# A change to a kernel

A Trainium2 kernel in raw Bass. Each change is traced through the code before it is run; then its result is given, and at the end why.

## The inputs

From the reference program:

~~~python
kernel_name = 'mk_flamingo_gated_d1_seqx_r2_4541a5'
~~~

The reference program's inputs, by name, type and shape:

~~~text
x: float32 [32, 224, 512]
ctx_768: float32 [32, 750, 384]
mask_BxS_bk0: bool [32, 224]
g_xattn: float32 [1]
g_ffn: float32 [1]
L0_xattn_Wq: float32 [512, 512]
L0_xattn_Wkv: float32 [1024, 384]
L0_ffn_w1: float32 [2048, 512]
L0_ffn_b1: float32 [2048]
L0_ffn_w2: float32 [512, 2048]
L0_ffn_b2: float32 [512]
~~~

## The kernel

This version passes the check below. Parts that the changes do not touch are left out, as marked.

~~~python
from contextlib import ExitStack
import concourse.bass as bass
from concourse import mybir
F32, F32R = mybir.dt.float32, mybir.dt.float32r
BF16, F16 = mybir.dt.bfloat16, mybir.dt.float16
I32, U8 = mybir.dt.int32, mybir.dt.uint8
ALU = mybir.AluOpType
ACT = mybir.ActivationFunctionType
AX = mybir.AxisListType
LN_EPS = 1e-5
RMS_EPS = 1e-5
CLIP = 1e-5
# ... lines 13 to 16 left out
def gated_cross_attention_bit_ffn(nc, x, ctx_t, mask_row, mask_col, g_xattn, g_ffn,
                                  wq_t, wkv_t, w1_t, b1, w2_t, b2, out):
    B, S, D = x.shape
    C, M = ctx_t.shape[1], ctx_t.shape[2]
    F = w1_t.shape[1]
    H = 16
    HD = D // H
    SCALE = HD ** -0.5
    DC, CC, FC = D // 128, C // 128, F // 128
    NBLK = 4
    R = S // NBLK
    HPG = 128 // HD
    NG = H // HPG
# ... lines 30 to 32 left out
    RP = 2 * RM
    MJ = 6
    MC = M // MJ
    MH = MJ // 2
    BANK = 512
# ... lines 38 to 40 left out
    ROWS = B * S
    NT = ROWS // 128
    PT = S // 2
    RING = 8
    FU = F // 2
    WP = F // 2
# ... lines 47 to 51 left out
    with outer:
        def sem(name):
            return outer.enter_context(nc.semaphore(name))
        def allocator(stack):
            return lambda name, shape, dt=F32: stack.enter_context(nc.sbuf_tensor(name, shape, dt))
        attn_d = nc.dram_tensor("attn_rows", [ROWS, D], F32, kind="Internal").ap()
        vmean_d = nc.dram_tensor("vmean_rows", [B, D], F32, kind="Internal").ap()
        x1_d = nc.dram_tensor("x1_rows", [ROWS, D + 1], F32, kind="Internal").ap()
        xq_d = nc.dram_tensor("xq_rows", [ROWS, D], BF16, kind="Internal").ap()
# ... lines 61 to 64 left out
        psum = outer.enter_context(nc.psum_tensor("psum", [128, 8, BANK], F32))
        banks = psum[:].rearrange("p a b -> p (a b)")
        sb = allocator(outer)
        gates = sb("gates", [128, 2])
        ident = sb("ident", [128, 128])
# ... lines 70 to 76 left out
        gelu_in, bias_out, y_out = sb("gelu_in", [128, 1]), sb("bias_out", [128, 1]), sb("y_out", [128, 1])
# ... lines 78 to 80 left out
        f_x, f_c = sb("f_x", [PT, 2, D + 1]), sb("f_c", [PT, 2, D])
        f_q = sb("f_q", [PT, 2, D], BF16)
        f_stats, f_mv = sb("f_stats", [PT, 2, 6]), sb("f_mv", [PT, 2, 2])
# ... lines 84 to 89 stand in the diff
        wkv_h, wkv_l = sb("wkv_h", [128, CC, 2 * D], F32R), sb("wkv_l", [128, CC, 2 * D], F32R)
        y = sb("y", [128, CC, M])
        y_h, y_l = sb("y_h", [128, 2, CC, M], F32R), sb("y_l", [128, 2, CC, M], F32R)
        projection.close()
        sb = allocator(outer)
        b1_row = sb("b1_row", [128, F])
        x1 = sb("x1", [128, RING, D + 1])
# ... lines 97 to 109 left out
        ones = sb("ones", [128, 128])
        w_part = sb("w_part", [128, WP])
        w_sums = sb("w_sums", [128, B])
        w_sum = sb("w_sum", [128, 2])
# ... lines 114 to 122 stand in the diff
        mcol = sb("mcol", [RP, B * NBLK])
        k_h, k_l = sb("k_h", [128, NG, M], F32R), sb("k_l", [128, NG, M], F32R)
# ... lines 125 to 136 left out
        prob = sb("prob", [RP, 2, M])
        prob_t = sb("prob_t", [MC, 2, 2, MJ, RP])
# ... lines 139 to 144 stand in the diff
        wq_raw = stage[:, at:at + DC * D].rearrange("p (c n) -> p c n", c=DC)
        at += DC * D
        wkv_raw = stage[:, at:at + CC * 2 * D].rearrange("p (c n) -> p c n", c=CC)
        ps_score = [banks[:, 2 * BANK * e:2 * BANK * e + M] for e in range(2)]
        ps_pt = [[psum[0:MC, 2 * e + hf, 0:MH * RP] for hf in range(2)] for e in range(2)]
        ps_proj = [psum[:, 4 + i, :] for i in range(2)]
        ps_xt = psum[:, 4, 0:DC * RP]
        ps_q = psum[:, 5, 0:NG * RP].rearrange("p (g n) -> p g n", g=NG)
        ps_o = psum[:, 6, 0:NG * RM].rearrange("p (g n) -> p g n", g=NG)
# ... lines 154 to 159 stand in the diff
        ps_ht = [halves[:, 4 + g, :] for g in range(2)]
        ps_y = psum[:, 6, :]
        ps_x = psum[:].bitcast(BF16)[:, 7, 0:DC * 128]
# ... lines 163 to 169 stand in the diff
        class Flow:
            def __init__(self, name):
# ... lines 172 to 178 left out
            def primed(self):
                return (self.k, self.kh, self.kl, self.v, self.va, self.vd, self.yh, self.yl, self.y, self.yfree, *self.st)
        main, aside = Flow("a"), Flow("s")
        a_mask, a_gin = sem("a_mask"), sem("a_gin")
        a_wq, a_wk, a_wv, a_w = sem("a_wq"), sem("a_wk"), sem("a_wv"), sem("a_w")
        a_mrow, a_live = sem("a_mrow"), sem("a_live")
        a_const, a_zero, a_head = sem("a_const"), sem("a_zero"), sem("a_head")
        a_gate, a_flag, a_mcol = sem("a_gate"), sem("a_flag"), sem("a_mcol")
        a_whi, a_wlo, a_wqs = sem("a_whi"), sem("a_wlo"), sem("a_wqs")
        a_y, a_yh, a_yl, a_yfree = main.y, main.yh, main.yl, main.yfree
        a_kl, a_va, a_vd = main.kl, main.va, main.vd
        a_wuse, a_wsum, a_wmm, a_wmean = sem("a_wuse"), sem("a_wsum"), sem("a_wmm"), sem("a_wmean")
        a_b2 = sem("a_b2")
        own_f = sem("own_f")
        own_ident, own_var, own_dve, own_w = sem("own_ident"), sem("own_var"), sem("own_dve"), sem("own_w")
        s_zero, s_done = sem("s_zero"), sem("s_done")
        c_st, c_end = sem("c_st"), [sem(f"c_end{i}") for i in range(2)]
        met_pe, met_pool, met_sp, met_slow = sem("met_pe"), sem("met_pool"), sem("met_sp"), sem("met_slow")
        class Path:
            def __init__(self, slot):
# ... lines 199 to 205 left out
                self.pt, self.pa, self.pd = sem(f"p{slot}_pt"), sem(f"p{slot}_pa"), sem(f"p{slot}_pd")
                self.o, self.oe = sem(f"p{slot}_o"), sem(f"p{slot}_oe")
                self.rows, self.on = sem(f"p{slot}_rows"), sem(f"p{slot}_on")
            def primed(self):
                return (self.x, self.st, self.mv, self.rstd, self.xn, self.xt, self.xe, self.q, self.qh, self.ql,
# ... lines 211 to 224 stand in the diff
                    first()
                    with self.eng.Fori(0, end) as b:
                        f = self.eng.value_load(kind[0:1, bass.ds(b, 1)])
                        with self.eng.If(f > 1):
                            work(b, self.eng.snap(self.n))
                            self.eng.reg_add(self.n, self.n, 1)
                        with self.eng.Else():
                            self.eng.sem_inc(met_slow, 1)
# ... lines 233 to 249 stand in the diff
            final()
        def loads_ahead(b):
            return not isinstance(b, int) or b + 2 < B
# ... lines 253 to 262 left out
        b_bias, b_b1 = sem("b_bias"), sem("b_b1")
# ... lines 264 to 272 left out
        def is_step(s, n):
            return isinstance(s, int) and s == n
        def is_early(s):
            return isinstance(s, int) and s < EARLY
        def run_steps(eng, step, first, end):
            for s in range(first, RING):
                step(s, s, 0)
            with eng.Fori(1, NT // RING - 1) as u:
                for j in range(RING):
                    step(eng.snap(u * RING + j), j, u)
            for s in range(NT - RING, end):
# ... lines 284 to 297 stand in the diff
                               ALU.mult, ALU.add).then_inc(own_f, 1)
            pool.wait_ge(own_f, 1)
            pool.tensor_scalar(f_c[:, h, :], f_x[:, h, 0:D], c[:, NEGM:NEGM + 1], 1.0, ALU.add, ALU.mult).then_inc(xc_done, 1)
            pool.wait_ge(own_f, 2)
            pool.tensor_tensor(c[:, FAC:FAC + 1], c[:, FVAR:FVAR + 1], half[0:PT, :], ALU.pow).then_inc(own_f, 1)
            pool.wait_ge(xc_done, n)
            pool.sem_inc(met_pool, 1)
# ... lines 305 to 314 stand in the diff
            pool.tensor_tensor(c[:, XINV:XINV + 1], clip, minus[0:PT, :], ALU.pow).then_inc(own_f, 1)
            pool.wait_ge(own_f, 2)
            pool.tensor_scalar(c[:, XS:XS + 1], c[:, XINV:XINV + 1], LEVELS, c[:, FAC:FAC + 1], ALU.mult, ALU.mult).then_inc(own_f, 1)
            pool.wait_ge(own_f, 3)
            pool.tensor_scalar(f_c[:, h, :], f_c[:, h, :], c[:, XS:XS + 1], ROUND, ALU.mult, ALU.add).then_inc(own_f, 1)
            pool.wait_ge(own_f, 4)
            pool.tensor_scalar(f_q[:, h, :], f_c[:, h, :], -ROUND, 1.0, ALU.add, ALU.mult).then_inc(out_done, 1)
            pool.sem_clear(own_f)
        with nc.Block() as block:
            @block.sync
            def _(sp):
# ... lines 326 to 331 left out
                    sp.dma_start(xa[RM:RM + R, :], rows(x_flat, b + 1, RB)).then_inc(last.x, 16)
                sp.dma_start(wq_raw, wq_t.rearrange("(c p) n -> p c n", p=128)).then_inc(a_wq, 16)
# ... lines 334 to 341 stand in the diff
                        sp.sem_inc(met_sp, 1)
                        sp.dma_start(y[:], ctx_t[bass.ds(b + 2, 1)].rearrange("a (c p) m -> p (a c) m", p=128)).then_inc(a_y, 16)
                    if j == 1 and more_pairs(t, 2):
                        sp.wait_ge(last.xt, t + 2 + ONE)
                        sp.sem_inc(met_sp, 1)
                        load_pair(2 * t + 4)
                def results(b):
                    sp.wait_ge(last.on, b + 1 + ONE)
# ... lines 350 to 359 stand in the diff
                        elif h == 0:
                            sp.dma_start(f_c[:, 0, :], vmean_d[bass.ds(b, 1), :].to_broadcast([PT, D])).then_inc(f.ld[0], 16)
                        else:
                            if whole:
                                sp.dma_start(f_c[0:R, 1, :], rows(attn_d, b, 2)).then_inc(f.ld[1], 16)
# ... lines 365 to 371 stand in the diff
                        sp.sem_inc(met_sp, 1)
                        sp.dma_start(rows(x1_to, b, 2 * h, 2), f_x[:, h, :]).then_inc(f.st[h], 16)
                        sp.dma_start(rows(xq_to, b, 2 * h, 2), f_q[:, h, :]).then_inc(f.st[h], 16)
                def stored(b):
                    sp.wait_ge(last.st, 32 * (b + 1) + ONE)
                    sp.sem_inc(met_sp, 1)
# ... lines 378 to 381 left out
                def w2_piece(b, t, j):
                    sp.wait_ge(a_wuse, b + ONE)
                    sp.sem_inc(met_sp, 1)
                    sp.dma_start(w_part[:].rearrange("p (c n) -> p c n", n=D),
                                 w2_t[bass.ds((2 * t + j) * 256, 256), :].rearrange("(c p) n -> p c n", p=128)).then_inc(a_w, 16)
# ... lines 387 to 405 left out
                def slow_finish(n):
                    for h in range(2):
                        sp.wait_ge(aside.st[h], n * 32 + ONE)
                        sp.sem_inc(met_sp, 1)
                    sp.sem_inc(s_done, 1)
                slow_sp = Slow(sp, "sp")
                slow_sp.each(B, slow_first, slow, slow_finish)
# ... lines 413 to 422 stand in the diff
                            sp.sem_inc(met_sp, 1)
                        sp.dma_start(xq[:, slot, :], xq_d[bass.ds(k * 128, 128), :]).then_inc(b_xq[slot], 16)
                        slot, n = ring_at(j, u, -2, RING)
                        if exists(k - RING):
                            sp.wait_ge(t_yo, k - RING + 1)
# ... lines 428 to 437 stand in the diff
                        sp.sem_inc(met_sp, 1)
                        sp.dma_start(out_flat[bass.ds(k * 128, 128), :], yo[:, (j - LAG - 2) % 2, :]).then_inc(b_st[(j - LAG - 2) % 2], 16)
                def copies(b, done):
                    sp.dma_start(rows(x1_d, b, 0, NBLK), rows(x1_s, b, 0, NBLK)).then_inc(done, 16)
                    sp.dma_start(rows(xq_d, b, 0, NBLK), rows(xq_s, b, 0, NBLK)).then_inc(done, 16)
# ... lines 443 to 448 left out
                def copy_one(b, done):
                    with sp.If(sp.snap(slow_sp.most) > 1):
                        f = sp.value_load(kind[0:1, b:b + 1])
                        with sp.If(f > 1):
                            copies(b, done)
                            sp.wait_ge(done, 32)
                        with sp.Else():
                            sp.sem_inc(met_slow, 1)
                    with sp.Else():
                        sp.sem_inc(met_slow, 1)
# ... lines 459 to 468 left out
                for i in range(4):
                    whole = B // 8 if i < 3 else B // 8 - 2
# ... lines 471 to 489 left out
                copier.each(B - 2, copies_first, lambda b, n: copies(b, c_st), copies_finish)
                sp.wait_ge(main.k, 2 * NG * B + ONE)
                sp.wait_ge(main.v, MJ * B + ONE)
                sp.wait_ge(last.q, B // 2 + ONE)
# ... lines 494 to 522 stand in the diff
                def split_y(b, slot, f=main):
                    for c in range(CC):
                        pool.wait_ge(f.yh, CC * b + c + 1 + ONE)
                        pool.tensor_tensor(y_l[:, slot, c, :], y[:, c, :], y_h[:, slot, c, :].bitcast(F32),
                                           ALU.subtract).then_inc(f.yl, 1)
                def rstd(p, n):
                    pool.wait_ge(p.mv, n + 1 + ONE)
                    pool.sem_inc(met_pool, 1)
                    pool.tensor_scalar(x_var[:], x_mv[:, 1:2], 1.0, LN_EPS, ALU.mult, ALU.add).then_inc(own_var, 1)
# ... lines 532 to 556 stand in the diff
                    piece = slice(at_, at_ + WP) if isinstance(b, int) else bass.ds(at_, WP)
                    pool.tensor_copy(w_now[:], w_cols[:, column]).then_inc(own_w, 1)
                    pool.wait_ge(own_w, 1)
                    pool.wait_ge(a_w, 16 * (b + 1) + ONE)
                    pool.sem_inc(met_pool, 1)
                    pool.tensor_scalar(w_part[:], w_part[:], w_now[:], ROUND, ALU.mult, ALU.add).then_inc(own_w, 1)
# ... lines 563 to 569 left out
                def period(b, j, t, late):
# ... lines 571 to 585 left out
                def middle():
                    pool.wait_ge(a_wmean, 4 + ONE)
                def step(s, j, u):
# ... lines 589 to 597 left out
                    k = s - LAG - 1
                    if exists(k):
                        at_, slot = (j - LAG - 1) % 2, (j - LAG - 1) % RING
                        pool.wait_ge(t_ye, k + 1)
# ... lines 602 to 619 stand in the diff
                        rstd(rest, pool.snap(n * NBLK + k))
                    for part in (summed, centred, rounded):
                        for h in range(2):
                            part(n, h, aside)
# ... lines 624 to 630 left out
            def _(act):
# ... lines 632 to 674 left out
                def first_half(p, n1, g, e):
                    act.wait_ge(p.pt, n1 + (2 * (2 * g + e) + 1))
                    act.activation(prob_t[:, g % 2, e, 0:MH, :].rearrange("p j n -> p (j n)"), ps_pt[e][0],
                                   ACT.Copy).then_inc(p.pa, 1)
                def even(b, t):
# ... lines 680 to 764 left out
                def period(b, j, t, late):
                    if j == 0:
                        even(b, t)
                    else:
                        odd(b, t, has_part(b), projects_ahead(b))
# ... lines 770 to 788 left out
                def step(s, j, u):
                    if exists(s):
                        gelu(s, j, 0)
                        gelu(s, j, 1)
                    integers(s, j)
                    if exists(s):
                        squares(s, j)
                    k = s - LAG
                    if exists(k):
                        at_, c = (j - LAG) % 2, cols[:, (j - LAG) % RING, :]
                        act.wait_ge(t_y, k + 1)
                        if exists(k - 2):
                            at2, n = ring_at(j, u, LAG + 2, 2)
                            act.wait_ge(b_st[at2], 16 * n)
                        act.activation(yo[:, at_, :], ps_y, ACT.Copy, scale=c[:, HDEQ:HDEQ + 1]).then_inc(t_ye, 1)
                def final():
                    b = B - 1
                    n0, n1 = b * NP + ONE, b * (2 * NP) + ONE
                    for g in range(NG - 1):
                        for e in range(2):
                            softmax(last, n0, g, e)
                        for e in range(2):
                            first_half(last, n1, g, e)
                    for e in range(2):
# ... lines 813 to 820 stand in the diff
                    integers(1, 1)
# ... lines 822 to 854 left out
            def _(dve):
# ... lines 856 to 858 left out
                for i in range(HPG):
                    for e in range(2):
# ... lines 861 to 873 stand in the diff
                    dve.wait_ge(p.x, arrived)
                    dve.bn_stats(x_stats[:], p.buf[:]).then_inc(own_dve, 1)
                    dve.wait_ge(own_dve, 1)
                    dve.bn_aggr(x_mv[:], x_stats[:]).then_inc(p.mv, 1)
                    dve.sem_clear(own_dve)
# ... lines 879 to 904 left out
                def second_half(p, n1, g, e):
                    dve.wait_ge(p.pt, n1 + (2 * (2 * g + e) + 2))
                    dve.tensor_copy(prob_t[:, g % 2, e, MH:MJ, :].rearrange("p j n -> p (j n)"), ps_pt[e][1]).then_inc(p.pd, 1)
                def heads_out(p, n, g):
                    dve.wait_ge(p.o, NG * n + g + 1 + ONE)
                    dve.tensor_copy(o_t[:, g, :], ps_o[:, g, :]).then_inc(p.oe, 1)
                def divided(p, n, stored):
                    dve.wait_ge(p.rows, n + 1 + ONE)
                    dve.reciprocal(rden[:], ps_den).then_inc(own_dve, 1)
                    dve.wait_ge(own_dve, 1)
                    dve.tensor_scalar(rden[:], rden[:], gates[0:RM, 0:1], 1.0, ALU.mult, ALU.mult).then_inc(own_dve, 1)
                    dve.wait_ge(own_dve, 2)
                    dve.wait_ge(p.st, stored)
                    dve.tensor_tensor(attn[:].rearrange("p (m e d) -> p m e d", m=NP, e=2),
                                      ps_rows.rearrange("p (m e d) -> p m e d", m=NP, e=2),
# ... lines 920 to 931 stand in the diff
                                      apply_absolute_value=True).then_inc(a_wuse, 1)
# ... lines 933 to 935 left out
                for c in range(CC):
                    dve.wait_ge(a_yh, c + 1 + ONE)
# ... lines 938 to 944 left out
                def even(b, t, late):
# ... lines 946 to 1051 left out
                def period(b, j, t, late):
                    if j == 0:
                        even(b, t, late)
                    else:
                        odd(b, t, late, has_part(b), projects_ahead(b))
                def middle():
# ... lines 1058 to 1072 left out
                def widened(s, j, u, i):
                    slot, n = ring_at(j, u, 0, RING)
                    if i == 0:
                        dve.wait_ge(b_x1[slot], 16 * n)
                        if exists(s - 2):
                            dve.wait_ge(t_hq, s - 1)
                    at_ = slice(FU * i, FU * i + FU)
                    dve.wait_ge(t_h, 2 * s + i + 1)
                    dve.scalar_tensor_tensor(out=hid[:, j % 2, at_], in0=ps_h_early if is_early(s) else ps_h[i],
                                             scalar=x1[:, slot, D:D + 1], in1=b1_row[:, at_],
                                             op0=ALU.mult, op1=ALU.add).then_inc(t_he, 1)
# ... lines 1084 to 1101 left out
                def peak(s, j):
                    dve.wait_ge(t_g, 2 * s + 2)
                    dve.tensor_reduce(cols[:, j % RING, HMAX:HMAX + 1], hid[:, j % 2, :], AX.X, ALU.max,
                                      apply_absolute_value=True).then_inc(t_max, 1)
                def step(s, j, u):
# ... lines 1107 to 1112 left out
                    if exists(k):
                        for g in range(2):
# ... lines 1115 to 1117 left out
                            dve.tensor_scalar(hq_t[:, j % 2, FU * g:FU * g + FU], ps_ht[g], HALF_BIAS, 1.0,
                                              ALU.subtract, ALU.mult).then_inc(t_hd, 1)
                    if exists(s + 1):
                        inputs(s + 1, j + 1)
# ... lines 1122 to 1170 stand in the diff
                    k_half(n, 0, 0, 0, aside)
                    v_chunk(n, 0, 0, 1, aside)
# ... lines 1173 to 1194 left out
                    for part in (x1_moments, x1_peak):
                        for h in range(2):
                            part(n, h, aside)
                def slow_first():
# ... lines 1199 to 1211 stand in the diff
                    for c in range(DC):
                        mm = pe.transpose(ps_xt[:, RP * c:RP * c + RP], p.buf[:, 128 * c:128 * c + 128], ident[0:RP, 0:RP])
# ... lines 1214 to 1266 left out
                def turn_out(p, n, g):
                    pe.wait_ge(p.oe, NG * n + g + 1 + ONE)
                    pe.sem_inc(met_pe, 1)
                    pe.transpose(ps_rows[:, 128 * g:128 * g + 128], o_t[:, g, :], ident[:])
                def sums(p):
                    for e in range(2):
# ... lines 1273 to 1279 stand in the diff
                    pe.wait_ge(a_kl, k0 - (2 * NG - 2))
# ... lines 1281 to 1286 stand in the diff
                    pe.wait_ge(a_kl, k0)
                    k_half(0, 1, 0, 0)
                    turn_prob(last, n0, 0, 0)
                    turn_prob(last, n0, 0, 1)
                    pe.wait_ge(a_va, MH * m + 1 + ONE)
                    v_chunk(0, 1, 1)
                    pe.wait_ge(last.pa, n0 + 2)
                    pe.wait_ge(last.pd, n0 + 2)
# ... lines 1295 to 1300 stand in the diff
                    pe.wait_ge(a_vd, MH * m + 1 + ONE)
                    v_chunk(0, 1, 2)
# ... lines 1303 to 1342 left out
                def odd(b, t, attends, projects):
# ... lines 1344 to 1434 left out
                    if projects:
                        k_half(1, 0, 3, 1, (2,))
# ... lines 1437 to 1449 stand in the diff
                    if i == 0:
                        pe.wait_ge(t_xe, s + 1)
                    if is_early(s):
                        if s > 0 or i > 0:
                            pe.wait_ge(t_he, 2 * s + i)
                    elif exists(s - 1):
                        pe.wait_ge(t_he, 2 * (s - 1) + i + 1)
                    out_ = ps_h_early if is_early(s) else ps_h[i]
                    for o in range(2):
                        at_ = FU * i + BANK * o
                        for c in range(DC):
                            mm = pe.matmul(out_[:, BANK * o:BANK * o + BANK], xq_t[:, j % 2, 128 * c:128 * c + 128],
                                           w1_q[:, c, at_:at_ + BANK], start=(c == 0), stop=(c == DC - 1))
                    mm.then_inc(t_h, 1)
# ... lines 1464 to 1472 left out
                def step(s, j, u):
# ... lines 1474 to 1503 left out
                def final():
# ... lines 1505 to 1536 left out
                    pe.wait_ge(last.pa, n0 + 6)
                    pe.wait_ge(last.pd, n0 + 6)
                    scores(last, 1, 3)
                    widened(1, 1, 0)
                    weighted(last, n0, 1, 2)
                    turn_prob(last, n0, 3, 0)
# ... lines 1543 to 1551 stand in the diff
                    k0, v0 = pe.snap(n * (2 * NG) + ONE), pe.snap(n * MH + ONE)
                    pe.wait_ge(aside.yl, CC * (n + 1) + ONE)
# ... lines 1554 to 1584 left out
                    with pe.Fori(0, NBLK) as k:
# ... lines 1586 to 1599 left out
                        pe.wait_ge(rest.on, i + 1 + ONE)
                        pe.sem_inc(met_pe, 1)
                def slow_first():
                    pe.wait_ge(a_wlo, 2)
# ... lines 1604 to 1612 stand in the diff
           L0_ffn_w1, L0_ffn_b1, L0_ffn_w2, L0_ffn_b2):
# ... lines 1614 to 1617 left out
    batches, queries = mask.shape
# ... lines 1619 to 1625 left out
    for name in _LAUNCH:
        a = np.ascontiguousarray(laid_out[name])
        arrays["in_" + name] = a
        args.append(nc.dram_tensor("in_" + name, a.shape, mybir.dt.from_np(a.dtype), kind="ExternalInput").ap())
# ... lines 1630 to 1633 left out
~~~

## The check

Each version is built for the chip and then run in the instruction-level simulator with its race detector on. The run must end, and the outputs must be finite and agree with the reference within bounds. A version can fail by a data race, a semaphore race, a deadlock, NaN or inf, wrong values, a read of memory that it has not written, or a refusal by the build. The simulator fills memory that was never written with NaN and refuses most reads of bytes that still belong to an earlier tile.

## Change 1, to the kernel above

~~~diff
--- before.py
+++ after.py
@@ -84,6 +84,7 @@
         f_cols = sb("f_cols", [PT, 2, 8])
         b2_row = sb("b2_row", [PT, D])
         (NEGM, FVAR, FAC, XMAX, XINV, XS) = range(6)
+        sets = [(f_x, f_c, f_q, f_stats, f_mv, f_cols)]
         projection = ExitStack()
         sb = allocator(projection)
         wq_s = sb("wq_s", [128, DC, D])
@@ -114,9 +115,8 @@
         w_cols, w_now = sb("w_cols", [128, B]), sb("w_now", [128, 1])
         head_col = sb("head_col", [128, 2])
         gates_in = sb("gates_in", [128, 2])
-        live_b = sb("live_b", [B, NBLK], I32)
-        live = sb("live", [1, B, NBLK], I32)
-        live_rest = sb("live_rest", [1, B], I32)
+        live_b = sb("live_b", [B, NBLK])
+        live_rest, kind_b = sb("live_rest", [B, 1]), sb("kind_b", [B, 1])
         kind = sb("kind", [1, B], I32)
         most = sb("most", [1, 1], I32)
         mcol8 = sb("mcol8", [RP, B * NBLK], U8)
@@ -139,6 +139,14 @@
         o_t = sb("o_t", [128, NG, RM])
         attn = sb("attn", [RM, D])
         xs = w_part[0:RP, 0:D]
+        end_ = v[0:PT, 0].rearrange("p j n -> p (j n)")
+        cuts = [0]
+        def cut(n):
+            cuts.append(cuts[-1] + n)
+            return end_[:, cuts[-2]:cuts[-1]]
+        def two(piece):
+            return piece.rearrange("p (h n) -> p h n", h=2)
+        sets.append((two(cut(2 * (D + 1))), two(cut(2 * D)), two(cut(D).bitcast(BF16)), two(cut(12)), two(cut(4)), two(cut(16))))
         stage = w_q[:].bitcast(F32)
         mask_bytes = stage[0:B, 0:S // 4].bitcast(U8)
         at = S // 4
@@ -154,6 +162,8 @@
         ps_den = psum[0:RM, 6, NG * RP:NG * RP + 2 * NP]
         ps_w = psum[:, 6, 0:2]
         ps_rows = psum[0:RM, 7, :]
+        ps_kind = psum[0:1, 7, 0:B]
+        ps_warm = psum[:, 7, 0:128]
         halves = psum[:].bitcast(F16)
         ps_h = [banks[:, FU * i:FU * i + FU] for i in range(2)]
         ps_h_early = banks[:, 4 * BANK:4 * BANK + FU]
@@ -163,7 +173,7 @@
         ps_x_early = psum[:].bitcast(BF16)[:, 6, DC * 128:2 * DC * 128]
         EARLY = 2
         TURN, LAG = 2, 3
-        ENDS = (NT * 128 - S) // 128
+        ENDS = [(B - 2 + i) * S // 128 for i in range(2)]
         k_bank = [{(0, 0): 1, (0, 1): 1, (1, 0): 1, (1, 1): 0, (2, 0): 1, (2, 1): 1, (3, 0): 0, (3, 1): 1},
                   {(0, 0): 0, (0, 1): 0, (1, 0): 0, (1, 1): 1, (2, 0): 0, (2, 1): 1, (3, 0): 0, (3, 1): 1}]
         v_bank = [(0, 0, 0, 1, 0, 0), (1, 1, 1, 0, 1, 0)]
@@ -211,14 +221,14 @@
                         self.s, self.max, self.exp, self.pt, self.pa, self.pd, self.o, self.oe, self.rows, self.on)
         last, rest = Path(0), Path(1)
         ONE = 1
-        primed = (a_w, a_wuse, a_wsum, a_wmm, a_wmean, c_st, *main.primed(), *aside.primed(), *last.primed(), *rest.primed())
+        primed = (*main.primed(), *last.primed(), a_w, a_wuse, a_wsum, a_wmm, a_wmean, c_st, *aside.primed(), *rest.primed())
         RB = NBLK - 1
         class Slow:
             def __init__(self, eng, name):
                 self.eng = eng
                 self.n, self.most = eng.alloc_register("slow_" + name), eng.alloc_register("most_" + name)
                 eng.reg_mov(self.n, 0)
-                eng.wait_ge(a_flag, 4)
+                eng.wait_ge(a_flag, 5)
                 eng.load(self.most, most[0:1, 0:1])
             def each(self, end, first, work, finish):
                 with self.eng.If(self.eng.snap(self.most) > 1):
@@ -233,17 +243,19 @@
                     finish(self.eng.snap(self.n))
                 with self.eng.Else():
                     self.eng.sem_inc(met_slow, 1)
-        def loop(eng, start, end):
-            return nc.Fori(start, end, engines=[eng.engine], hint_back_edge=True)
-        def batches(eng, period, middle, final, first=0):
+        def loop(eng, start, end, hint):
+            return nc.Fori(start, end, engines=[eng.engine], hint_back_edge=hint)
+        def batches(eng, period, middle, final, first=0, hint=False, peeled=0):
             period(-1, 1, -1, False)
             for b in range(2 * first):
                 period(b, b, 0, False)
-            with loop(eng, first, B // 4) as t:
+            with loop(eng, first, B // 4, hint) as t:
                 for j in range(2):
                     period(eng.snap(2 * t + j), j, t, False)
             middle()
-            with loop(eng, B // 4, B // 2 - 1) as t:
+            for b in range(B // 2, B // 2 + 2 * peeled):
+                period(b, b % 2, B // 4, True)
+            with loop(eng, B // 4 + peeled, B // 2 - 1, hint) as t:
                 for j in range(2):
                     period(eng.snap(2 * t + j), j, t, True)
             period(B - 2, 0, B // 2 - 1, True)
@@ -284,14 +296,17 @@
                 step(s, s % RING, s // RING)
         def ring_at(j, u, lag, ring):
             return (j - lag) % ring, u * (RING // ring) + (j - lag) // ring + 1
-        def ffn_sum(pool, h, x1_done):
+        def ffn_sum(pool, h, x1_done, w):
+            f_x, f_c, f_q, f_stats, f_mv, f_cols = sets[w]
             pool.tensor_tensor(f_x[:, h, 0:D], f_c[:, h, :], f_x[:, h, 0:D], ALU.add).then_inc(x1_done, 1)
-        def ffn_moments(dve, h, own, mom_done):
+        def ffn_moments(dve, h, own, mom_done, w):
+            f_x, f_c, f_q, f_stats, f_mv, f_cols = sets[w]
             dve.bn_stats(f_stats[:, h, :], f_x[:, h, 0:D]).then_inc(own, 1)
             dve.wait_ge(own, 1)
             dve.bn_aggr(f_mv[:, h, :], f_stats[:, h, :]).then_inc(mom_done, 1)
             dve.sem_clear(own)
-        def ffn_centre(pool, h, xc_done, x1b_done, n):
+        def ffn_centre(pool, h, xc_done, x1b_done, n, w):
+            f_x, f_c, f_q, f_stats, f_mv, f_cols = sets[w]
             c = f_cols[:, h, :]
             pool.tensor_scalar(c[:, NEGM:NEGM + 1], f_mv[:, h, 0:1], -1.0, 1.0, ALU.mult, ALU.mult).then_inc(own_f, 1)
             pool.tensor_scalar(c[:, FVAR:FVAR + 1], f_mv[:, h, 1:2], 1.0 + RMS_EPS, LN_EPS * RMS_EPS,
@@ -305,10 +320,12 @@
             pool.tensor_tensor(f_x[:, h, 0:D], b2_row[:], f_x[:, h, 0:D], ALU.add).then_inc(x1b_done, 1)
             pool.wait_ge(own_f, 3)
             pool.sem_clear(own_f)
-        def ffn_peak(dve, h, max_done):
+        def ffn_peak(dve, h, max_done, w):
+            f_x, f_c, f_q, f_stats, f_mv, f_cols = sets[w]
             dve.tensor_reduce(f_cols[:, h, XMAX:XMAX + 1], f_c[:, h, :], AX.X, ALU.max,
                               apply_absolute_value=True).then_inc(max_done, 1)
-        def ffn_round(pool, h, out_done):
+        def ffn_round(pool, h, out_done, w):
+            f_x, f_c, f_q, f_stats, f_mv, f_cols = sets[w]
             c, clip = f_cols[:, h, :], f_x[:, h, D:D + 1]
             pool.tensor_scalar(clip, c[:, XMAX:XMAX + 1], c[:, FAC:FAC + 1], CLIP, ALU.mult, ALU.max).then_inc(own_f, 1)
             pool.wait_ge(own_f, 1)
@@ -334,8 +351,6 @@
                 for i, g in enumerate((g_xattn, g_ffn)):
                     sp.dma_start(gates_in[:, i:i + 1], one_row(g).to_broadcast([128, 1])).then_inc(a_gin, 16)
                 sp.dma_start(b2_row[:], one_row(b2).to_broadcast([PT, D])).then_inc(a_b2, 16)
-                sp.wait_ge(a_flag, 1)
-                sp.dma_start(live[:], live_b[:]).then_inc(a_live, 16)
                 def ahead(b, j, t):
                     if loads_ahead(b):
                         sp.wait_ge(a_yl, CC * (b + 2) + ONE)
@@ -350,10 +365,12 @@
                     sp.sem_inc(met_sp, 1)
                     sp.dma_start(rows(attn_d, b, RB), attn[0:R, :]).then_inc(last.st, 16)
                     sp.dma_start(vmean_d[bass.ds(b, 1), :], attn[R:RM, :]).then_inc(last.st, 16)
-                def ffn_load(q, b, whole, f=main):
+                def ffn_load(q, b, whole, f=main, w=0):
+                    f_x, f_c = sets[w][0:2]
                     for h in range(2):
-                        sp.wait_ge(f.st[h], 32 * q + ONE)
-                        sp.sem_inc(met_sp, 1)
+                        if w == 0:
+                            sp.wait_ge(f.st[h], 32 * q + ONE)
+                            sp.sem_inc(met_sp, 1)
                         sp.dma_start(f_x[:, h, 0:D], rows(x_flat, b, 2 * h, 2)).then_inc(f.ld[h], 16)
                         if h == 0 and whole:
                             sp.dma_start(f_c[:, 0, :], rows(attn_d, b, 0, 2)).then_inc(f.ld[0], 16)
@@ -365,7 +382,8 @@
                             else:
                                 sp.dma_start(f_c[0:R, 1, :], vmean_d[bass.ds(b, 1), :].to_broadcast([R, D])).then_inc(f.ld[1], 16)
                             sp.dma_start(f_c[R:PT, 1, :], rows(attn_d, b, RB)).then_inc(f.ld[1], 16)
-                def ffn_store(q, b, f=main, x1_to=x1_d, xq_to=xq_d):
+                def ffn_store(q, b, f=main, x1_to=x1_d, xq_to=xq_d, w=0):
+                    f_x, f_q = sets[w][0], sets[w][2]
                     for h in range(2):
                         sp.wait_ge(f.x1b, 2 * q + h + 1)
                         sp.wait_ge(f.out, 2 * q + h + 1)
@@ -413,10 +431,11 @@
                 def step(s, j, u):
                     k = s + 2
                     if exists(k):
-                        if isinstance(k, int) and k == ENDS:
-                            for h in range(2):
-                                sp.wait_ge(main.st[h], 32 * B + ONE)
-                            copy_one(B - 1, c_end[1])
+                        for i in range(2):
+                            if is_step(k, ENDS[i]):
+                                for h in range(2):
+                                    sp.wait_ge(main.st[h], 32 * (B - 1 + i) + ONE)
+                                copy_one(B - 2 + i, c_end[i])
                         slot, n = ring_at(j, u, -2, 4)
                         if exists(k - 4):
                             sp.wait_ge(t_xt, k - 4 + 1)
@@ -428,10 +447,12 @@
                             sp.sem_inc(met_sp, 1)
                         sp.dma_start(x1[:, slot, :], x1_d[bass.ds(k * 128, 128), :]).then_inc(b_x1[slot], 16)
                     if is_step(s, 2):
-                        ffn_load(B - 1, B - 1, False)
-                        copy_one(B - 2, c_end[0])
+                        stored(B - 1)
+                        ffn_load(B - 1, B - 1, False, main, 1)
                     if is_step(s, NT - RING):
-                        ffn_store(B - 1, B - 1)
+                        ffn_store(B - 2, B - 2)
+                    if is_step(s, ENDS[0] - 2):
+                        ffn_store(B - 1, B - 1, main, x1_d, xq_d, 1)
                     k = s - LAG - 2
                     if exists(k):
                         sp.wait_ge(t_yo, k + 1)
@@ -494,29 +515,28 @@
                 sp.wait_ge(a_yl, CC * B + ONE)
                 step(-2, -2, 0)
                 sp.dma_start(b1_row[:], one_row(b1).to_broadcast([128, F])).then_inc(b_bias, 16)
+                w2_piece(B - 1, B // 8 - 1, 1)
                 step(-1, -1, 0)
+                step(0, 0, 0)
+                step(1, 1, 0)
                 stored(B - 2)
                 ffn_load(B - 2, B - 2, False)
-                w2_piece(B - 1, B // 8 - 1, 1)
-                step(0, 0, 0)
-                ffn_store(B - 2, B - 2)
                 results(B - 1)
-                stored(B - 1)
-                run_steps(sp, step, 1, NT + LAG + 2)
+                run_steps(sp, step, 2, NT + LAG + 2)
                 for i in range(2):
                     sp.wait_ge(b_st[i], 16 * (NT // 2))
             @block.gpsimd
             def _(pool):
+                pool.memset(ident[:], 0.0).then_inc(own_ident, 1)
+                pool.wait_ge(own_ident, 1)
+                pool.affine_select(out=ident[:], in_=ident[:], compare_op=ALU.not_equal, fill=1.0, base=0,
+                                   pattern=[[-1, 128]], channel_multiplier=1).then_inc(a_const, 1)
+                pool.wait_ge(a_const, 1)
                 for s in primed:
                     pool.sem_inc(s, ONE)
                 pool.memset(half[:], -0.5).then_inc(a_const, 1)
                 pool.memset(round_col[:], ROUND_HALF).then_inc(a_const, 1)
                 pool.memset(ones[:], 1.0).then_inc(a_const, 1)
-                pool.memset(ident[:], 0.0).then_inc(own_ident, 1)
-                pool.wait_ge(own_ident, 1)
-                pool.affine_select(out=ident[:], in_=ident[:], compare_op=ALU.not_equal, fill=1.0, base=0,
-                                   pattern=[[-1, 128]], channel_multiplier=1).then_inc(own_ident, 1)
-                pool.wait_ge(own_ident, 2)
                 pool.tensor_copy(ident_h[:], ident[:]).then_inc(a_const, 1)
                 pool.tensor_copy(ident_b[:], ident[:]).then_inc(a_const, 1)
                 pool.memset(minus[:], -1.0).then_inc(a_const, 1)
@@ -532,25 +552,25 @@
                     pool.wait_ge(own_var, 1)
                     pool.tensor_tensor(x_rstd[:], x_var[:], half[0:RP, :], ALU.pow).then_inc(p.rstd, 1)
                     pool.sem_clear(own_var)
-                pool.wait_ge(a_const, 6)
+                pool.wait_ge(a_const, 7)
                 rstd(last, 0)
                 pool.wait_ge(a_gate, 1)
                 pool.wait_ge(a_b2, 16)
                 pool.tensor_scalar(b2_row[:], b2_row[:], gates[0:PT, 1:2], 1.0, ALU.mult, ALU.mult).then_inc(own_f, 1)
                 pool.wait_ge(own_f, 1)
                 pool.sem_clear(own_f)
-                def summed(q, h, f=main):
+                def summed(q, h, f=main, w=0):
                     pool.wait_ge(f.ld[h], (32, 48)[h] * (q + 1))
                     pool.sem_inc(met_pool, 1)
-                    ffn_sum(pool, h, f.x1)
-                def centred(q, h, f=main):
+                    ffn_sum(pool, h, f.x1, w)
+                def centred(q, h, f=main, w=0):
                     pool.wait_ge(f.mom, 2 * q + h + 1)
                     pool.sem_inc(met_pool, 1)
-                    ffn_centre(pool, h, f.xc, f.x1b, 2 * q + h + 1)
-                def rounded(q, h, f=main):
+                    ffn_centre(pool, h, f.xc, f.x1b, 2 * q + h + 1, w)
+                def rounded(q, h, f=main, w=0):
                     pool.wait_ge(f.max, 2 * q + h + 1)
                     pool.sem_inc(met_pool, 1)
-                    ffn_round(pool, h, f.out)
+                    ffn_round(pool, h, f.out, w)
                 def weights(b):
                     at_ = (b - B // 2) * WP
                     column = slice(b, b + 1) if isinstance(b, int) else bass.ds(b, 1)
@@ -602,18 +622,22 @@
                         pool.sem_inc(met_pool, 1)
                         pool.tensor_tensor(yo[:, at_, :], yo[:, at_, :], x1[:, slot, 0:D], ALU.add).then_inc(t_yo, 1)
                     for h in range(2):
-                        if is_step(s, 3):
-                            summed(B - 1, h)
-                        if is_step(s, 5):
-                            centred(B - 1, h)
+                        if is_step(s, 4):
+                            summed(B - 1, h, main, 1)
+                        if is_step(s, 6):
+                            centred(B - 1, h, main, 1)
+                        if is_step(s, NT - RING):
+                            rounded(B - 1, h, main, 1)
+                    for h in range(2):
+                        if is_step(s, 4):
+                            centred(B - 2, h)
                         if is_step(s, 7):
-                            rounded(B - 1, h)
+                            rounded(B - 2, h)
                 def final():
-                    for part in (summed, centred, rounded):
-                        for h in range(2):
-                            part(B - 2, h)
+                    weights(B - 1)
+                    for h in range(2):
+                        summed(B - 2, h)
                     step(1, 1, 0)
-                    weights(B - 1)
                 def slow(b, n):
                     split_y(n, 1, aside)
                     with pool.Fori(0, NBLK) as k:
@@ -813,8 +837,6 @@
                         softmax(last, n0, NG - 1, e)
                     gelu(0, 0, 0)
                     gelu(0, 0, 1)
-                    for e in range(2):
-                        first_half(last, n1, NG - 1, e)
                     squares(0, 0)
                     gelu(1, 1, 0)
                     gelu(1, 1, 1)
@@ -861,13 +883,16 @@
                         dve.memset(head_col[HD * i:HD * i + HD, e:e + 1], SCALE if i % 2 == e else 0.0).then_inc(a_head, 1)
                 dve.wait_ge(a_mrow, 16)
                 dve.tensor_reduce(live_b[:], mask_bytes.rearrange("b (k r) -> b k r", r=R), AX.X, ALU.max).then_inc(a_flag, 1)
-                dve.wait_ge(a_live, 16)
-                dve.tensor_reduce(live_rest[:], live[:, :, 0:NBLK - 1], AX.X, ALU.max).then_inc(a_flag, 1)
+                dve.wait_ge(a_flag, 1)
+                dve.tensor_reduce(live_rest[:], live_b[:, 0:NBLK - 1], AX.X, ALU.max).then_inc(a_flag, 1)
                 dve.wait_ge(a_flag, 2)
-                dve.scalar_tensor_tensor(out=kind[:], in0=live_rest[:], scalar=2.0, in1=live[:, :, NBLK - 1],
+                dve.scalar_tensor_tensor(out=kind_b[:], in0=live_rest[:], scalar=2.0, in1=live_b[:, NBLK - 1:NBLK],
                                          op0=ALU.mult, op1=ALU.max).then_inc(a_flag, 1)
-                dve.wait_ge(a_flag, 3)
+                dve.wait_ge(a_live, 1)
+                dve.tensor_copy(kind[:], ps_kind).then_inc(a_flag, 1)
+                dve.wait_ge(a_flag, 4)
                 dve.tensor_reduce(most[:], kind[:], AX.X, ALU.max).then_inc(a_flag, 1)
+                slow_dve = Slow(dve, "dve")
                 dve.wait_ge(a_zero, 3)
                 dve.wait_ge(a_head, 2 * HPG)
                 def moments(p, n, arrived):
@@ -920,12 +945,12 @@
                                       rden[:].rearrange("p (e m a) -> p m e a", e=2, a=1).to_broadcast([RM, NP, 2, HD]),
                                       ALU.mult).then_inc(p.on, 1)
                     dve.sem_clear(own_dve)
-                def x1_moments(q, h, f=main):
+                def x1_moments(q, h, f=main, w=0):
                     dve.wait_ge(f.x1, 2 * q + h + 1)
-                    ffn_moments(dve, h, own_dve, f.mom)
-                def x1_peak(q, h, f=main):
+                    ffn_moments(dve, h, own_dve, f.mom, w)
+                def x1_peak(q, h, f=main, w=0):
                     dve.wait_ge(f.xc, 2 * q + h + 1)
-                    ffn_peak(dve, h, f.max)
+                    ffn_peak(dve, h, f.max, w)
                 def weights(b):
                     dve.wait_ge(a_w, 16 * (b + 1) + ONE)
                     dve.tensor_reduce(w_sums[:, bass.ds(b, 1)], w_part[:], AX.X, ALU.add,
@@ -1122,49 +1147,51 @@
                     if exists(s):
                         peak(s, j)
                     for h in range(2):
-                        if is_step(s, 4):
-                            x1_moments(B - 1, h)
+                        if is_step(s, 2 + h):
+                            x1_moments(B - 2, h)
+                        if is_step(s, 5):
+                            x1_moments(B - 1, h, main, 1)
                         if is_step(s, 6):
-                            x1_peak(B - 1, h)
+                            x1_peak(B - 2, h)
+                        if is_step(s, 7):
+                            x1_peak(B - 1, h, main, 1)
                 def final():
                     b = B - 1
                     n0, n1 = b * NP + ONE, b * (2 * NP) + ONE
                     negated_max(last, n0, 0, 0)
                     negated_max(last, n0, 0, 1)
-                    dve.wait_ge(b_bias, 16)
-                    dve.tensor_scalar(b1_row[:], b1_row[:], bias_out[:], 1.0, ALU.mult, ALU.mult).then_inc(b_b1, 1)
                     second_half(last, n1, 0, 0)
                     second_half(last, n1, 0, 1)
                     inputs(0, 0)
                     negated_max(last, n0, 1, 0)
                     negated_max(last, n0, 1, 1)
+                    dve.wait_ge(b_bias, 16)
+                    dve.tensor_scalar(b1_row[:], b1_row[:], bias_out[:], 1.0, ALU.mult, ALU.mult).then_inc(b_b1, 1)
                     heads_out(last, b, 0)
-                    x1_moments(b - 1, 0)
-                    dve.wait_ge(b_b1, 1)
-                    widened(0, 0, 0, 0)
                     second_half(last, n1, 1, 0)
                     second_half(last, n1, 1, 1)
                     inputs(1, 1)
-                    x1_moments(b - 1, 1)
+                    dve.wait_ge(b_b1, 1)
+                    widened(0, 0, 0, 0)
                     negated_max(last, n0, 2, 0)
                     negated_max(last, n0, 2, 1)
                     heads_out(last, b, 1)
-                    widened(0, 0, 0, 1)
                     second_half(last, n1, 2, 0)
                     second_half(last, n1, 2, 1)
-                    for h in range(2):
-                        x1_peak(b - 1, h)
+                    widened(0, 0, 0, 1)
                     negated_max(last, n0, 3, 0)
                     negated_max(last, n0, 3, 1)
                     heads_out(last, b, 2)
+                    for e in range(2):
+                        second_half(last, n1, 3, e)
+                        dve.wait_ge(last.pt, n1 + (2 * (2 * 3 + e) + 1))
+                        dve.tensor_copy(prob_t[:, 1, e, 0:MH, :].rearrange("p j n -> p (j n)"), ps_pt[e][0]).then_inc(last.pa, 1)
                     widened(1, 1, 0, 0)
-                    second_half(last, n1, 3, 0)
-                    second_half(last, n1, 3, 1)
                     inputs(2, 2)
+                    heads_out(last, b, 3)
+                    peak(0, 0)
                     widened(1, 1, 0, 1)
-                    heads_out(last, b, 3)
                     divided(last, b, 32 * b + ONE)
-                    peak(0, 0)
                     columns(1, 1)
                     peak(1, 1)
                 def slow(b, n):
@@ -1199,13 +1226,16 @@
                     dve.memset(xs, 0.0).then_inc(s_zero, 1)
                 def slow_finish(n):
                     dve.wait_ge(s_done, 1)
-                slow_dve = Slow(dve, "dve")
                 slow_dve.each(B, slow_first, slow, slow_finish)
                 batches(dve, period, middle, final, 1)
                 run_steps(dve, step, EARLY, NT + TURN)
             @block.tensor
             def _(pe):
-                pe.wait_ge(a_const, 6)
+                pe.wait_ge(a_const, 1)
+                pe.wait_ge(a_flag, 3)
+                pe.matmul(ps_kind, kind_b[:], ident[0:B, 0:B], start=True, stop=True).then_inc(a_live, 1)
+                pe.wait_ge(a_const, 7)
+                slow_pe = Slow(pe, "pe")
                 def turn(p, n):
                     pe.wait_ge(p.xn, n + 1 + ONE)
                     pe.sem_inc(met_pe, 1)
@@ -1273,7 +1303,7 @@
                         mm = pe.matmul(ps_den[:, NP * e:NP * e + NP], ident[0:RP, RM * e:RM * e + RM], den[:],
                                        start=True, stop=True)
                     mm.then_inc(p.rows, 1)
-                def even(b):
+                def even(b, means):
                     n0, m = b * NP + ONE, b + 1
                     k0 = 2 * NG * m + ONE
                     pe.wait_ge(last.ql, 2 * b + 4 + ONE)
@@ -1281,6 +1311,9 @@
                     pe.wait_ge(last.pa, n0)
                     pe.wait_ge(last.pd, n0)
                     scores(last, 0, 0)
+                    if means:
+                        pe.wait_ge(a_wsum, 1 + ONE)
+                        pe.matmul(ps_w, ones[:], w_sum[:], start=True, stop=True).then_inc(a_wmm, 1)
                     pe.wait_ge(a_yl, CC * (b + 2) + ONE)
                     pe.wait_ge(a_kl, k0 - 1)
                     v_chunk(0, 1, 0)
@@ -1295,6 +1328,8 @@
                     scores(last, 0, 1)
                     pe.wait_ge(last.on, b + ONE)
                     pe.wait_ge(a_vd, MH * (b + 1) + ONE)
+                    if means:
+                        pe.wait_ge(a_wmean, 1 + ONE)
                     weighted(last, n0, 0, 0)
                     pe.wait_ge(a_kl, k0 + 1)
                     k_half(0, 1, 0, 1)
@@ -1437,13 +1472,9 @@
                     pe.sem_inc(a_yfree, 1)
                 def period(b, j, t, late):
                     if j == 0:
-                        even(b)
+                        even(b, isinstance(b, int) and b == B // 2)
                     else:
                         odd(b, t, has_part(b), projects_ahead(b))
-                def middle():
-                    pe.wait_ge(a_wsum, 1 + ONE)
-                    pe.matmul(ps_w, ones[:], w_sum[:], start=True, stop=True).then_inc(a_wmm, 1)
-                    pe.wait_ge(a_wmean, 1 + ONE)
                 def low_halves(t, n):
                     return t.bitcast(F16).rearrange("p (n e) -> p n e", e=2)[:, 128 * n:128 * n + 128, 0]
                 def widened(s, j, i):
@@ -1543,9 +1574,9 @@
                     turn_prob(last, n0, 3, 1)
                     turn_out(last, b, 2)
                     inputs(2, 2, 0)
-                    widened(1, 1, 1)
                     pe.wait_ge(t_xe, 3)
                     weighted(last, n0, 1, 3)
+                    widened(1, 1, 1)
                     turn_out(last, b, 3)
                     sums(last)
                 def slow(b, n):
@@ -1604,9 +1635,11 @@
                     pe.wait_ge(a_wqs, 1)
                 def slow_finish(n):
                     pe.wait_ge(s_done, 1)
-                slow_pe = Slow(pe, "pe")
                 slow_pe.each(B, slow_first, slow, slow_finish)
-                batches(pe, period, middle, final)
+                pe.wait_ge(a_yh, CC + ONE)
+                for i in range(20):
+                    pe.transpose(ps_warm, ident[:], ident[:])
+                batches(pe, period, lambda: None, final, 0, True, 1)
                 run_steps(pe, step, EARLY, NT + LAG)
 _LAUNCH = ("x", "ctx_t", "mask_row", "mask_col", "g_xattn", "g_ffn", "wq_t", "wkv_t", "w1_t", "b1", "w2_t", "b2")
 def kernel(x, ctx_768, mask_BxS_bk0, g_xattn, g_ffn, L0_xattn_Wq, L0_xattn_Wkv,
~~~

### Trace

1. Hunks in order.
- `sets`: two operand sets. Set 1 is cut from `v[0:PT, 0]`.
- `live_b`, `live_rest` and `kind_b` become F32 columns. `ps_kind` and `ps_warm` lie in bank 7.
- `ENDS` becomes a pair. `primed` is reordered. `Slow` waits for `a_flag` 5.
- `batches` gains `peeled` and `hint`.
- The ffn helpers take `w`.
- SP: the `live` DMA goes. `ffn_load` with w=1 skips its `f.st` wait. The tail of loads, stores and copies moves.
- Pool: `ident` is built first and counts in `a_const` (7). The FFN parts of B-2 and B-1 are redistributed over `final` and steps 4, 6, 7 and NT-RING.
- ACT: the last `first_half` calls leave `final`.
- DVE: new kind chain, reordered `final`, moments and peaks in steps 2 to 7.
- PE: kind matmul, 20 warm transposes, the mean matmul moved into `even(B//2)`, and `widened(1, 1, 1)` after `weighted(last, n0, 1, 3)`.

2. Is the `a_const` count right? The increments are ident 1, half 2, round_col 3, ones 4, ident_h 5, ident_b 6, minus 7. Pool waits for `a_const` 1 before issuing the rest, so value 1 means ident alone. Closed.

3. Kind chain. DVE writes `live_b` (1), waits 1; `live_rest` (2), waits 2; `kind_b` (3). PE waits for 3 and for ident, then computes `kind_b.T @ ident[0:B, 0:B]`, giving [1, B] in bank 7, and increments `a_live` to 1. DVE copies to I32 `kind` (4), waits 4, and writes `most` (5). `Slow` waits for 5. Values 0 to 3 survive fp32. PE needs only Pool's first instructions, DVE and the mask DMA behind `a_mrow`, so there is no cycle. DVE reads `ps_kind` before flag 4, and PE passes `Slow` only at 5, so the later warm writes to bank 7 cannot collide with that read.

4. Warm transposes: fp32 [128,128], 128 columns of bank 7. The next users of the bank are PE writes behind them in order, and DVE's later reads of it wait for those writes. The slow path ends at `s_done`. `pe.wait_ge(a_yh, CC + ONE)` needs ACT's first split; ACT's lines are left out, though DVE also waits for these counts in its preamble.

5. Peeling. For b = B//2 and B//2+1, j = 0 and 1 and t = B//4; the loop then starts at B//4+1. No period is lost. The mean matmul writes bank 6 after `a_wsum`, the same guard as before, and `weighted(last, n0, 0, 0)`, the next `ps_o` write, comes after `a_wmean`. Could `ql` or the first `kl` values be made only after another engine's `middle`? That would deadlock, but the producers are left out. The `a_yl` and `k0 - 1` waits, the likelier late ones, stand behind the matmul.

6. Set 1 size. The cuts are 2(D+1) + 2D + D + 12 + 4 + 16. For D = 512 that is 2594 words against MJ·D = 3072, if v's row is D wide. The BF16 piece is D words = 2D halves, so `two` gives [PT,2,D]. Each field is written before being read: loads fill f_x and f_c, the statistics and columns come from DVE and Pool, and column D comes from `ffn_round`. Slot 0 of v serves even batches. The load sits behind `stored(B - 1)`, hence behind DVE's `divided` and all of PE's `weighted` reads. Memory closes.

7. SP steps 0 and 1 now run before `stored(B - 2)`. Their slots lie over the closed projection area. The waits `main.k` 2·NG·B, `main.v` MJ·B, `last.q` and `a_yl` CC·B stand before `step(-2)`, so all projections are done. Closed.

8. DVE now increments `last.pa` for g = 3. Could those meet PE's `last.pa, n0 + 6` in place of ACT's? DVE needs `p.pt` from `turn_prob(last, n0, 3, 0)`, which PE issues after that wait. Closed. DVE's second-half wait covers the first half of each `e` too.

9. DVE final order. PE `widened(1, 1, 0)` needs `t_he` 2, which is DVE's `widened(0,0,0,1)`, before `negated_max` 3. `t_xe` 3 comes from `inputs(2, 2)`, after `widened(1,1,0,0)`, whose `t_h` 3 exists. `weighted` 3 feeds `heads_out` 3, and `widened(1,1,0,1)` follows PE's `widened(1,1,1)`. No cycle in the printed part.

10. FFN counts. Pool: summed B-2 in final; summed B-1 and centred B-2 at step 4; centred B-1 at 6; rounded B-2 at 7; rounded B-1 at NT-RING. DVE: moments B-2 at 2 and 3, B-1 at 5; peak B-2 at 6, B-1 at 7. Each counter rises in q order. Stores: B-2 at NT-RING. At s = ENDS[0]-2 the wait `32*(B-1)` comes first, then store B-1, and ENDS[1] waits for 32B. For S = 128 this is s = NT-4 then NT-3, ordered. The `st` counter never has two batches open.

11. Is `f.ld` protected in the same way? With w=1, both batches use `main.ld`. B-2's load adds 32 to ld[0] and 48 to ld[1]. Pool waits `(32, 48)[h] * (q + 1)`, i.e. 32(B-1) for q = B-2. B-1's load then adds to the same semaphores. Before, `sp.wait_ge(f.st[h], 32 * q + ONE)` put the B-1 load after B-2's store, hence after Pool's wait. That wait is now under `if w == 0`.

12. Search for another order between Pool's B-2 wait and SP's B-1 load. SP passes `results(B - 1)` on `last.on`, `stored(B - 1)` on `last.st`, and step 2 on `t_xt` 1. `last.on` comes from DVE's `divided`. Everything printed before it in DVE's final hangs on PE and ACT; `x1_moments(b - 1, ...)`, the former link to Pool's sum, moved to steps 2 and 3, behind `divided`. `last.st` counts only the attention stores. Completion of those later DMAs does not prove the earlier loads landed: the Trainium skill (DMA: Bandwidth & Descriptors) says completion is not FIFO per issuing engine.

13. So Pool may still be at `pool.wait_ge(f.ld[0], 32*(B-1))` when B-1's increments arrive. With 31 of B-2's 32 increments in, one from B-1 meets the wait while a share of f_x or f_c of set 0 is unlanded. The same page warns of two DMAs in flight sharing one semaphore. In ordinary timing B-2's load ends long before, so values would be right; the defect is one of ordering.

14. Weighing. Kind chain, set 1 memory, `last.pa`, store order and counts close. The riskiest place is the shared `main.ld`: nothing printed orders B-1's increments after Pool's B-2 wait. A checker that accepts an already reached count, or queue order of DMAs, would let it through, so doubt remains. The forecast is a semaphore race on `main.ld`.

Verdict before the run: it fails with a semaphore race (chance of passing: 45 in 100).

### Result

The version failed with a semaphore race.

~~~text
SemaphoreRace: SP (I-1400) increments semaphore 110:a_ld0 from 992 to 1008 and is not ordered after Pool (I-2625)'s wait for it >= 992, which can be met by SP (I-1383) (incremented it to 976), SP (I-1384) (incremented it to 992) and also by SP (I-1384) (incremented it to 992) and this update: on hardware the wait may pass after either.
~~~

## Trying a fix

Steps 11 to 13 found this fault: Pool's wait for `a_ld0` >= 992 is `summed(B - 2, 0)`. I-1383 and I-1384 are B-2's loads, while I-1400 is B-1's first, unordered since `if w == 0` skips the wait. Pool's `x1` increments can order both halves.

~~~diff
--- before.py
+++ after.py
@@ -372,4 +372,7 @@
                             sp.wait_ge(f.st[h], 32 * q + ONE)
                             sp.sem_inc(met_sp, 1)
+                        else:
+                            sp.wait_ge(f.x1, 2 * q + h - 1)
+                            sp.sem_inc(met_sp, 1)
                         sp.dma_start(f_x[:, h, 0:D], rows(x_flat, b, 2 * h, 2)).then_inc(f.ld[h], 16)
                         if h == 0 and whole:
~~~

For q = B-1 the counts are 2B-3 and 2B-2, exactly what `summed(B - 2, h)` reaches after its `ld[h]` wait. Pool's sums stand in `final`, need B-2's load already issued, and precede every step that needs B-1, so no cycle appears in the printed lines. Set 1 stays in use. The remaining risk is a second fault hidden behind this message, in the reordered tail or in left-out lines. Chance of passing: 73 in 100.

The patched version passed the check.

The run confirms that the two `x1` waits close the race and that no further fault shows in the simulator; the patched version was not run on a chip. It cures the fault. Each half of B-1's load now waits for B-2's load and sum of the same half, and SP's later work queues behind it, but the load stays ahead of B-2's store. Separate `ld` semaphores for set 1 would be another place to mend.

## Why change 1 failed

The deciding rule for a wait for at least a count: an uncounted increment is safe when ordered after the wait or after the increments that the wait counted. Here it was after neither. Before the change, `ffn_store(B - 2, B - 2)` with its waits and the `f.st[h]` wait, all ahead of the load, supplied the first order. The Trainium skill's DMA page warns of two in-flight DMAs sharing one semaphore. A chip is exposed if part of B-2's load lands late; harm on a chip was not run.

The trace in hindsight. Steps 11 to 13 decided it, and their finding holds: the shared semaphore, the skipped wait and the lost link through `x1_moments`. Step 12's "hangs on PE and ACT" leaves out `dve.wait_ge(b_bias, 16)` and the wait for `b_x1[slot]` in `widened`, which SP DMAs meet and which give no link to Pool's sum. Step 3's range of 0 to 3 is too wide: with mask bytes of 0 and 1, `op1=ALU.max` gives 0 to 2, and its conclusion stands. The recount agrees: 32 and 48 increments per batch, 2594 words in set 1 for D = 512, and `a_const` 7. Steps 4 and 5 left ACT's first split and the producers of `ql` and `kl` to unprinted lines, step 6 assumed the layout and the slots of `v`, and step 7 assumed where the slots lie. The patched version keeps those parts and passes, which settles them for the simulator. The first run settles step 14's doubt: the checker does not accept a count merely because it is usually reached first.

To carry over. When a load gets a second buffer and its wait for the first buffer's release is dropped, check that the load's completion semaphore is also free: new increments that the earlier batch's wait does not count must be ordered after that wait or after the increments that it counts, or the new load needs a semaphore of its own.
